# A change to a kernel

A Trainium2 kernel in Tile. Each change is traced through the code before it is run; then its result is given, and at the end why.

## The inputs

From the reference program:

~~~python
kernel_name = 'mk_conv_seq_d1_conv_nchw512_10f044'
def setup_inputs(seed: int = 0):
    np.random.seed(seed)
    _w = jnp.asarray
    def _rec_inputs():
        import jax
        import jax.numpy as jnp
        _gk = jax.random.key(seed)
        x = 7.22e-05 + 1 * jax.random.normal(jax.random.fold_in(_gk, 1), (16, 512, 32, 32), jnp.float32)
        return x
    x = _rec_inputs()
    def _L0_conv_setup():
        import jax, jax.numpy as jnp
        import numpy as np
        NUM_HEADS = 4
        NUM_GROUPS = 8
        EPS = 1e-05
        key = jax.random.key(seed)
        ks = jax.random.split(key, 4)
        b, c, h, w = (16, 512, 32, 32)
        x = jax.random.normal(ks[0], (b, c, h, w), dtype=jnp.float32)
        norm_gamma = jnp.ones((c,), dtype=jnp.float32)
        norm_beta = jnp.zeros((c,), dtype=jnp.float32)
        qkv_w = jax.random.normal(ks[1], (3 * c, c), dtype=jnp.float32) * c ** (-0.5)
        qkv_b = jnp.zeros((3 * c,), dtype=jnp.float32)
        proj_w = jax.random.normal(ks[2], (c, c), dtype=jnp.float32) * c ** (-0.5)
        proj_b = jnp.zeros((c,), dtype=jnp.float32)
        return {'x': x, 'norm_gamma': norm_gamma, 'norm_beta': norm_beta, 'qkv_w': qkv_w, 'qkv_b': qkv_b, 'proj_w': proj_w, 'proj_b': proj_b}
    _L0_conv_all = _L0_conv_setup()
    _L0_conv_in = {k: v for k, v in _L0_conv_all.items() if k in ('norm_gamma', 'norm_beta', 'qkv_w', 'qkv_b', 'proj_w', 'proj_b', )}
    del _L0_conv_all
    return {
        "x": x,
        "L0_conv_norm_gamma": _L0_conv_in["norm_gamma"],
        "L0_conv_norm_beta": _L0_conv_in["norm_beta"],
        "L0_conv_qkv_w": _L0_conv_in["qkv_w"],
        "L0_conv_qkv_b": _L0_conv_in["qkv_b"],
        "L0_conv_proj_w": _L0_conv_in["proj_w"],
        "L0_conv_proj_b": _L0_conv_in["proj_b"],
    }
~~~

## The kernel

This version passes the check below. Parts that the changes do not touch are left out, as marked.

~~~python
import heapq
import math
from contextlib import ExitStack, nullcontext
import concourse.bass as bass
import concourse.tile as tile
from concourse import mybir
from concourse.bass import ds, ts
from concourse.masks import make_identity
from concourse._compat import with_exitstack
F32 = mybir.dt.float32
F32R = mybir.dt.float32r
I32 = mybir.dt.int32
AF = mybir.ActivationFunctionType
ALU = mybir.AluOpType
AX = mybir.AxisListType
P = 128
HEADS = 4
GROUPS = 8
EPS = 1e-5
BLK = 32
HALF = 512
C12 = 4096.0
DOWN = 1.0 - 2.0**-13
UP = 1.0 + 1.0 / C12
SEED = -C12 / (C12 + 1.0)
LIMIT = 1e20
def plain(t):
    return t.bitcast(F32)
class Norm:
    def __init__(self, nc, gn, ps, avg, neghalf, gamma, beta, ncc, n, tags=("acc", "acc")):
        self.tags = tags
        self.nc, self.gn, self.ps, self.avg, self.neghalf = nc, gn, ps, avg, neghalf
        self.gamma, self.beta, self.ncc, self.n = gamma, beta, ncc, n
        self.pin = lambda ins: ins
    def chunk(self, mv, x, c):
        for step in self.chunk_steps(mv, x, c):
            step()
    def chunk_steps(self, mv, x, c):
        nc = self.nc
        st = self.gn.tile([P, self.n // HALF, 6], F32, tag="st", name="st")
        def half(h):
            return nc.vector.bn_stats(st[:, h, :], x[:, ts(h, HALF)])
        def whole():
            return nc.vector.bn_aggr(mv[:, c, :], st.rearrange("p h s -> p (h s)"))
        return [lambda h=h: half(h) for h in range(self.n // HALF)] + [whole]
    def group(self, mv, first=0):
        for step in self.group_steps(mv, first):
            step()
        return self.result
    def group_steps(self, mv, first=0, sign=1.0):
        nc, gn, k = self.nc, self.gn, mv.shape[1]
        t = {}
        def tile_(n):
            t[n] = gn.tile([P, k], F32, tag=n, name=n)
            return t[n]
        def bank(n):
            tag = self.tags[n == "pv"]
            t[n] = self.ps.tile([P, HALF], F32, tag=tag, name=n)[:, :k]
            return t[n]
        def scale():
            ins = nc.vector.tensor_mul(tile_("sc"), t["rstd"], self.gamma[:, first : first + k])
            self.result = t["mu"], t["sc"]
            return ins
        return [
            lambda: nc.tensor.matmul(bank("pm"), self.avg, mv[:, :, 0], start=True, stop=True),
            lambda: nc.vector.tensor_sub(tile_("d"), mv[:, :, 0], t["pm"]),
            lambda: nc.vector.tensor_mul(tile_("d2"), t["d"], t["d"]),
            lambda: nc.vector.tensor_add(tile_("vv"), t["d2"], mv[:, :, 1]),
            lambda: nc.vector.tensor_scalar_mul(tile_("mu"), t["pm"], sign),
            lambda: nc.tensor.matmul(bank("pv"), self.avg, t["vv"], start=True, stop=True),
            lambda: nc.vector.tensor_scalar_add(tile_("ve"), t["pv"], EPS),
            lambda: nc.gpsimd.tensor_tensor(
                tile_("rstd"), t["ve"], self.neghalf[:, :k], ALU.pow
            ),
            scale,
        ]
    def shift(self, mu, sc, first=0):
        nc, k = self.nc, mu.shape[1]
        t = self.gn.tile([P, k], F32, tag="t", name="t")
        self.pin(nc.vector.tensor_mul(t, mu, sc))
        sh = self.gn.tile([P, k], F32, tag="sh", name="sh")
        self.pin(nc.vector.tensor_sub(sh, self.beta[:, first : first + k], t))
        return sh
    def apply(self, xn, x, sc, sh, c, on_scalar):
        i = slice(c, c + 1)
        if on_scalar:
            return self.nc.scalar.activation(
                xn, x, AF.Identity, bias=sh[:, i], scale=sc[:, i]
            )
        return self.nc.vector.tensor_scalar(xn, x, sc[:, i], sh[:, i], ALU.mult, ALU.add)
@with_exitstack
def attention_block(
    ctx: ExitStack,
    tc: tile.TileContext,
    x: bass.AP,
    gamma: bass.AP,
    beta: bass.AP,
    qkv_wT: bass.AP,
    qk_b: bass.AP,
    v_b: bass.AP,
    proj_wT: bass.AP,
    proj_b: bass.AP,
    out: bass.AP,
):
    nc = tc.nc
    B, C, N = x.shape
    NCC = C // P
    NH2 = N // HALF
    NB = N // P
    GC = C // GROUPS
    SCALE = 1.0 / math.sqrt(C // HEADS)
    assert C // HEADS == P and P % GC == 0 and GC % 32 == 0 and NCC == 4 and NH2 == 2
    dims = (B, C, N, NCC, NH2, NB, GC, SCALE)
    const = ctx.enter_context(tc.tile_pool(name="const", bufs=1))
    avg = const.tile([P, P], F32, name="avg")
    neghalf = const.tile([P, NCC], F32, name="neghalf")
    gamma_sb = const.tile([P, NCC], F32, name="gamma_sb")
    beta_sb = const.tile([P, NCC], F32, name="beta_sb")
    qkb_sb = const.tile([P, 2 * NCC], F32, name="qkb_sb")
    vb_sb = const.tile([P, NCC], F32, name="vb_sb")
    projb_sb = const.tile([P, NCC], F32, name="projb_sb")
    flag = const.tile([1, 1], I32, name="flag")
    consts = (avg, neghalf, gamma_sb, beta_sb, qkb_sb, vb_sb, projb_sb)
    sources = (gamma, beta, qkv_wT, qk_b, v_b, proj_wT, proj_b)
    with ExitStack() as fast:
        fast_path(fast, tc, x, sources, out, consts, flag, dims)
    redo = nc.values_load(flag[0:1, 0:1], min_val=0, max_val=1,
                          skip_runtime_bounds_check_because="a comparison's result: 0 or 1")
    with tc.If(redo > 0, label="redo"):
        with ExitStack() as general:
            general_path(general, tc, x, sources, out, consts, dims)
class Job:
    def __init__(self, name, needs, first, second, finish, passes, whole=False):
        self.name, self.needs, self.whole = name, needs, whole
        self.first, self.second, self.finish = first, second, finish
        self.behind, self.hold, self.lets_go, self.over, self.held = None, False, False, False, None
        self.cost = 0.857 * passes if whole else 3 * 0.227 * passes
AHEAD = 2
BANKS = 8
LAG = 4
SPLIT = (1,)
NEGATIVE = (0, 2, 3)
UNITS = tuple((2 * j + half + 2, ("w", j, half)) for j in range(8) for half in range(2)), (
    (4, ("w", 0, 0)), (5, ("w", 0, 1)), (6, ("w", 2, 0)), (7, ("w", 2, 1)),
    (8, ("w", 3, 0)), (9, ("w", 3, 1)), (9, ("d", 1, 0)), (9, ("s", 1, 0)),
    (10, ("d", 1, 1)), (10, ("s", 1, 1)),
    (11, ("w", 4, 0)), (12, ("w", 4, 1)), (13, ("h", 1, 0)), (13, ("h", 1, 1)),
    (14, ("w", 5, 0)), (15, ("w", 5, 1)), (16, ("w", 6, 0)), (17, ("w", 6, 1)),
    (18, ("w", 7, 0)), (19, ("w", 7, 1)),
)
ENDS = [{kind_j for _, kind_j in units[:2]} for units in UNITS], [
    {kind_j for _, kind_j in units[-2:]} for units in UNITS]
SUM_COST = 0.857 - len(SPLIT) / 8 * (0.857 - 3 * 0.227)
ORDERS = ((1, 4, 6, 2, 5, 7, 3), (1, 6, 7, 5, 4, 3, 2))
TOGETHER = ((1,), (6,), (7, 5), (4, 3), (2,))
CHAIN = (1, 6, 5, 3)
BEFORE = {p: (-1.0 / UP) ** i for i, p in enumerate(CHAIN)}
AFTER = {p: (-UP) ** i for i, p in enumerate(CHAIN)}
ADDS_TO = {1: ("c11",), 2: ("c11",), 6: ("c21",), 7: ("c21", "c22"), 4: ("c21",), 5: ("c22",),
           3: ("c12",)}
FACTOR_A = {1: "a11", 2: "a12", 3: "s4", 4: "a22", 5: "s1", 6: "s2", 7: "s3"}
FACTOR_B = {1: "b11", 2: "b21", 3: "b22", 4: "t4", 5: "t1", 6: "t2", 7: "t3"}
SUMS_A = (("s1", "+", "a21", "a22"), ("s2", "-", "s1", "a11"), ("s3", "-", "a11", "a21"),
          ("s4", "-", "a12", "s2"))
SUMS_B = {"t1": ("b12", "b11"), "t2": ("b22", "t1"), "t3": ("b22", "b12"), "t4": ("t2", "b21")}
def fast_path(ctx, tc, x, sources, out, consts, flag, dims):
    nc = tc.nc
    B, C, N, NCC, NH2, NB, GC, SCALE = dims
    gamma, beta, qkv_wT, qk_b, v_b, proj_wT, proj_b = sources
    avg, neghalf, gamma_sb, beta_sb, qkb_sb, vb_sb, projb_sb = consts
    DRAM, PSUM = bass.MemoryType.DRAM, bass.MemoryType.PSUM
    KAPPA = SCALE * UP**3
    KC = NCC // 2
    one = ctx.enter_context(tc.tile_pool(name="one", bufs=1))
    big = ctx.enter_context(tc.tile_pool(name="big", bufs=37))
    lpool = ctx.enter_context(tc.tile_pool(name="l", bufs=1))
    vpool = ctx.enter_context(tc.tile_pool(name="v", bufs=NB - len(SPLIT)))
    wpool = ctx.enter_context(tc.tile_pool(name="w", bufs=6))
    ypool = ctx.enter_context(tc.tile_pool(name="y", bufs=5))
    gn = ctx.enter_context(tc.tile_pool(name="gn", bufs=2))
    dpool = ctx.enter_context(tc.tile_pool(name="rows", bufs=4, space=DRAM))
    kept = ctx.enter_context(tc.tile_pool(name="kept", bufs=1, space=DRAM))
    ps = ctx.enter_context(tc.tile_pool(name="ps", bufs=1, space=PSUM))
    banks_in_turn = list(range(BANKS))
    def new_bank(name, hold=False):
        k = banks_in_turn.pop(0)
        if not hold:
            banks_in_turn.append(k)
        return ps.tile([P, HALF], F32, tag=f"acc{k}", name=name), k
    def let_go(k):
        banks_in_turn.append(k)
    latest = {}
    def pin(ins):
        latest[ins.ins.engine] = tc.keep_in_program_order(ins)
        return ins
    act, dve, pool, sp, pe = nc.scalar, nc.vector, nc.gpsimd, nc.sync, nc.tensor
    def whole_tile(name, dtype=F32):
        return big.tile([P, N], dtype, tag="big", name=name)
    def upper(h, a, on_scalar=False):
        if on_scalar:
            pin(act.mul(h, a, DOWN))
        else:
            pin(dve.tensor_scalar_mul(h, a, DOWN))
    done = set()
    def parts(key, a, side, on_scalar=False):
        t = [whole_tile(f"{'_'.join(map(str, key))}_{i}", F32R) for i in range(3)]
        return t, part_steps(t, a, side, on_scalar, key)
    def part_steps(t, a, side, on_scalar, key):
        h, s, r = t
        hf, sf = plain(h), plain(s)
        def last():
            pin(dve.scalar_tensor_tensor(r, sf, -C12, hf, ALU.mult, ALU.add))
            done.add(key)
        if side == "x":
            return [
                lambda: upper(h, a(), on_scalar),
                lambda: pin(dve.tensor_sub(s, a(), hf)),
                last,
            ]
        return [
            lambda: upper(h, a(), on_scalar),
            lambda: pin(dve.scalar_tensor_tensor(s, hf, UP, a(), ALU.mult, ALU.subtract)),
            last,
        ]
    kept_w, full_w, wt, raw_w = {}, {}, {}, {}
    for key in ([("qk", p, g) for p in ORDERS[0] for g in range(2)]
                + [(k, i) for k in ("v", "proj") for i in range(NCC)]):
        n = "kept_" + "_".join(map(str, key))
        kept_w[key] = kept.tile([P, 3 * HALF], F32, tag=n, name=n)
    def new_w(b, key):
        t = wpool.tile([P, 3 * HALF], F32R, tag="w", name=f"w_{b}_{'_'.join(map(str, key))}")
        wt[b, key] = [t[:, ts(i, HALF)] for i in range(3)]
        return plain(t)
    def load_w(b, key):
        pin(sp.dma_start(new_w(b, key), kept_w[key]))
        done.add(("w", b, key))
    def load_raw(key, t, eng=None):
        site, m = key
        raw_w[key] = t
        if site == "v":
            pin((eng or sp).dma_start(t, qkv_wT[ts(m, P), 2 * C : 3 * C]))
        else:
            pin((eng or sp).dma_start(
                t.rearrange("p (c n) -> p c n", c=NCC),
                proj_wT.rearrange("(c p) n -> p c n", p=P)[:, :, ts(m, P)],
            ))
        done.add(("raw", key))
    def load_factors(g, eng=None):
        src = qkv_wT.rearrange("(c p) n -> p c n", p=P)
        t = [whole_tile(f"blocks_{g}_{i}") for i in range(4)]
        for i, name in enumerate(("a11", "a12", "a21", "a22", "s1", "s2", "s3", "s4")):
            raw_w[name, g] = t[i // 2][:, ts(i % 2, HALF)]
            if i < 4:
                for w in range(2):
                    m = w * HEADS + 2 * g + i // 2
                    pin((eng or sp).dma_start(
                        raw_w[name, g][:, ts(w, KC * P)].rearrange("p (c n) -> p c n", c=KC),
                        src[:, ds(KC * (i % 2), KC), ts(m, P)],
                    ))
    def factor_sums(g):
        def sum_(to, sign, i, j):
            f = dve.tensor_add if sign == "+" else dve.tensor_sub
            pin(f(raw_w[to, g], raw_w[i, g], raw_w[j, g]))
        def scale(p):
            t = raw_w[FACTOR_A[p], g]
            pin(act.mul(t, t, BEFORE[p]))
        return ([lambda s=s: sum_(*s) for s in SUMS_A]
                + [lambda p=p: scale(p) for p in CHAIN[1:]])
    def make_w(b, key, on_scalar=True):
        full_w[b, key] = new_w(b, key)
        source = (FACTOR_A[key[1]], key[2]) if key[0] == "qk" else key
        return part_steps(wt[b, key], lambda: raw_w[source], "w", on_scalar, ("w", b, key))
    def keep_w(b, key):
        pin(pool.dma_start(kept_w[key], full_w.pop((b, key))))
    begun, in_chain = set(), {}
    raw_b, part_b, qkr, qp, kp, vs, os_, op = {}, {}, {}, {}, {}, {}, {}, {}
    def qk_job(b, p, pair):
        g, w = divmod(pair, 2)
        key, name = ("qk", p, g), FACTOR_B[p]
        def a(k, c):
            return wt[b, key][k][:, ts(w * KC + c, P)]
        def moving(k, c):
            return part_b[b, name][k][:, ts(c, HALF)]
        def first():
            return [(a(1, c), moving(2, c)) for c in range(KC)]
        def second():
            return [(a(k, c), moving(k // 2, c)) for c in range(KC) for k in (0, 2)]
        def finish(bank):
            if (b, w, 2 * g) not in qkr:
                for h in (2 * g, 2 * g + 1):
                    qkr[b, w, h] = whole_tile(f"qk_{b}_{w}_{h}")
            scale = AFTER.get(p, -1.0 if p == 4 else 1.0)
            for name in ADDS_TO[p]:
                row, half = int(name[1]) - 1, int(name[2]) - 1
                c = qkr[b, w, 2 * g + row][:, ts(half, HALF)]
                m = w * HEADS + 2 * g + row
                if (b, pair, name) not in begun:
                    begun.add((b, pair, name))
                    if p == 7:
                        pin(dve.tensor_scalar_add(c, bank, qkb2[:, m : m + 1]))
                        continue
                    pin(act.activation(c, bank, AF.Identity, bias=qkb2[:, m : m + 1],
                                       scale=scale))
                elif abs(scale) == 1.0:
                    (pin(dve.tensor_add(c, c, bank)) if scale > 0 else
                     pin(dve.tensor_sub(c, c, bank)))
                else:
                    pin(dve.scalar_tensor_tensor(c, bank, scale, c, ALU.mult, ALU.add))
            done.add(("qk", b, p, pair))
        job = Job(("qk", b, p, pair), [("w", b, key), ("xp", b, name)], first, second, finish, KC)
        i = CHAIN.index(p) if p in CHAIN else -1
        if i >= 0:
            job.hold, job.lets_go = True, i == len(CHAIN) - 1
            job.behind = in_chain.get((b, pair))
            in_chain[b, pair] = job
        return job
    def whole_qk_job(b, w, h, half):
        m = w * HEADS + h
        def second():
            return [(raw_w[f"a{h % 2 + 1}{c // KC + 1}", h // 2][:, ts(w * KC + c % KC, P)],
                     x_of(b, c, half)) for c in range(NCC)]
        def finish(bank):
            if half == 0:
                qkr[b, w, h] = whole_tile(f"qk_{b}_{w}_{h}")
            pin(act.activation(qkr[b, w, h][:, ts(half, HALF)], bank, AF.Identity,
                               bias=qkb2[:, m : m + 1], scale=1.0 / UP))
            done.add(("qkw", b, w, h, half))
        return Job(("qkw", b, w, h, half), [("xn", b, c, half) for c in range(NCC)], None, second,
                   finish, NCC, True)
    again = {}
    def load_again(b, m, half):
        t = again[b, m, half] = ypool.tile([P, HALF], F32, tag="y", name=f"y_{b}_{m}_{half}")
        pin(pool.dma_start(t, x[b, ts(m, P), ts(half, HALF)]))
    def proj_job(b, m, half):
        i = ts(half, HALF)
        key = ("proj", m)
        def w(k, c):
            return wt[b + 1, key][k][:, ts(c, P)]
        def first():
            return [(w(1, c), op[b, c][2][:, i]) for c in range(NCC)]
        def second():
            return [(w(k, c), op[b, c][k // 2][:, i]) for c in range(NCC) for k in (0, 2)]
        def finish(bank):
            assert ("pb", m) in done
            t = again.pop((b, m, half))
            pin(dve.scalar_tensor_tensor(t, bank, pb2[:, m : m + 1], t, ALU.add, ALU.add))
            pin((sp if b == B - 1 else pool).dma_start(out[b, ts(m, P), i], t))
        return Job(("proj", b, m, half), [("w", b + 1, key)] + [("op", b, c) for c in range(NCC)],
                   first, second, finish, NCC)
    def v_job(b, j):
        whole = b == 0
        def w(k, c):
            return wt[b, ("v", c)][k]
        def block(c):
            return f"b{c // KC + 1}{j // (NB // 2) + 1}"
        i = lambda c: ds(c % KC * HALF + j % (NB // 2) * P, P)
        def first():
            return [(part_b[b, block(c)][2][:, i(c)], w(1, c)) for c in range(NCC)]
        def second():
            if whole:
                return [(raw_b[b, block(c)][:, i(c)], raw_w["v", c]) for c in range(NCC)]
            return [(part_b[b, block(c)][k // 2][:, i(c)], w(k, c))
                    for c in range(NCC) for k in (0, 2)]
        def finish(bank):
            if whole:
                vs[b, j] = (vpool.tile([P, C], F32, tag="vp00" if j in SPLIT else "v",
                                       bufs=1 if j in SPLIT else None, name=f"v_{b}_{j}"))
                pin(act.copy(vs[b, j], bank))
            elif j in SPLIT:
                vp[b, j] = [vpool.tile([P, C], F32R, tag=f"vp{SPLIT.index(j)}{i}", bufs=1,
                                       name=f"vp_{b}_{j}_{i}") for i in range(3)]
                vs[b, j] = whole_tile(f"v_{b}_{j}")[:, :C]
                pin(act.mul(vs[b, j], bank, UP))
                z = start["v", b, NB - 1] - 4
                spread(z, z + 6, part_steps(vp[b, j], lambda: vs[b, j], "w", True, ("vp", b, j)))
            else:
                vs[b, j] = vpool.tile([P, C], F32, tag="v", name=f"v_{b}_{j}")
                pin(act.mul(vs[b, j], bank, -UP if j in NEGATIVE else 1.0))
        half = j // (NB // 2)
        needs = [("xn", b, c, half) for c in range(NCC)] if whole else [
            k for c in range(NCC) for k in (("w", b, ("v", c)), ("xp", b, block(c)))]
        return Job(("v", b, j), needs, first, second, finish, NCC, whole)
    pt, tot, po, bank_of, ep, vp = {}, {}, {}, {}, {}, {}
    def score_job(b, h, j, half):
        i = ts(half, HALF)
        def finish(bank):
            if half == 0:
                pt[b, h, j] = whole_tile(f"p_{b}_{h}_{j}")
            pin(act.activation(pt[b, h, j][:, i], bank, AF.Exp, scale=KAPPA))
        def first():
            return [(kp[b, h][1][:, ts(j, P)], qp[b, h][2][:, i])]
        def second():
            return [(kp[b, h][k][:, ts(j, P)], qp[b, h][k // 2][:, i]) for k in (0, 2)]
        return Job(("att", b, h, j, half), [("qp", b, h), ("kp", b, h)], first, second, finish, 1)
    def split_exponentials(b, h, j):
        ep[b, h, j], steps = parts(("ep", b, h, j), lambda: pt[b, h, j], "x", True)
        return steps
    def sum_up(b, h, kind, j, half):
        i = ts(half, HALF)
        unit = b, h, kind, j, half
        first, last = (unit[2:] in ends[b > 0] for ends in ENDS)
        if first:
            po[half], bank_of[half] = new_bank(f"po_{b}_{h}_{half}", True)
        def add(w, m, stop=False):
            pin(pe.matmul(po[half], w, m, start=first, stop=stop, skip_group_check=True))
        if kind == "w":
            add(vs[b, j][:, ts(h, P)], pt[b, h, j][:, i], last)
        elif kind == "s":
            pin(act.mul(po[half], po[half], SEED))
        else:
            assert {("ep", b, h, j), ("vp", b, j)} <= done, unit
            for k in (1,) if kind == "d" else (0, 2):
                add(vp[b, j][k][:, ts(h, P)], ep[b, h, j][2 if k == 1 else k // 2][:, i])
        if last:
            if half == 0:
                os_[b, h] = whole_tile(f"o_{b}_{h}")
            pin(act.copy(os_[b, h][:, i], po[half]))
            let_go(bank_of[half])
            done.add(("o", b, h, half))
    def running_sum(b, h, j):
        if j == 0:
            return
        t = pt[b, h, j]
        if j == 1:
            tot[b, h] = whole_tile(f"tot_{b}_{h}")
            pin(dve.tensor_add(tot[b, h], pt[b, h, 0], t))
        else:
            pin(dve.tensor_add(tot[b, h], tot[b, h], t))
        if j == NB - 1 and (b, h) != (B - 1, HEADS - 1):
            denominators(b, h)
    spans = one.tile([BLK, B * HEADS], F32, name="spans")
    rinv = {}
    def sums_over_keys(b, h):
        turned = whole_tile(f"tt_{b}_{h}")
        pin(dve.transpose(turned, tot.pop((b, h))))
        part = lpool.tile([P, N // BLK], F32, tag="part", name=f"part_{b}_{h}")
        pin(dve.tensor_reduce(part, turned.rearrange("p (c m) -> p c m", m=BLK), AX.X, ALU.add))
        l = lpool.tile([BLK, 4, BLK], F32, tag="l", name=f"l_{b}_{h}")
        pin(dve.tensor_add(l[:, 0, :], part[ts(0, BLK), :], part[ts(1, BLK), :]))
        pin(dve.tensor_add(l[:, 1, :], part[ts(2, BLK), :], part[ts(3, BLK), :]))
        pin(dve.tensor_add(l[:, 2, :], l[:, 0, :], l[:, 1, :]))
        return l
    def span(b, h, l, r):
        worst = lpool.tile([BLK, BLK], F32, tag="worst", name=f"worst_{b}_{h}")
        i = b * HEADS + h
        pin(dve.scalar_tensor_tensor(
            worst, l, 1.0, r, ALU.mult, ALU.max, accum_out=spans[:, i : i + 1]
        ))
    def denominators(b, h):
        l = sums_over_keys(b, h)
        pin(dve.transpose(l[:, 3, :], l[:, 2, :]))
        r = lpool.tile([BLK, BLK], F32, tag="r", bufs=2, name=f"r_{b}_{h}")
        pin(dve.reciprocal(r, l[:, 3, :]))
        row = dpool.tile([1, N], F32, tag="row", name=f"row_{b}_{h}")
        pin(pool.dma_start(row.rearrange("o (c i) -> (o c) i", i=BLK), r))
        span(b, h, l[:, 3, :], r)
        rinv[b, h] = whole_tile(f"rinv_{b}_{h}")
        pin(pool.dma_start(rinv[b, h], row.to_broadcast((P, N))))
    def divide(b, h):
        o = os_[b, h]
        assert {("o", b, h, 0), ("o", b, h, 1)} <= done
        pin(dve.scalar_tensor_tensor(o, o, UP**2 if b else UP, rinv.pop((b, h)), ALU.mult, ALU.mult))
        done.add(("o", b, h))
    norm = {}
    def x_of(b, c, half):
        return raw_b[b, f"b{c // KC + 1}{half + 1}"][:, ts(c % KC, HALF)]
    def load_x(b, c, half, eng=None):
        name = f"b{c // KC + 1}{half + 1}"
        if (b, name) not in raw_b:
            raw_b[b, name] = whole_tile(f"x_{b}_{name}")
        pin((eng or pool).dma_start(x_of(b, c, half), x[b, ts(c, P), ts(half, HALF)]))
    def chunk_steps(b, c):
        if c == 0:
            norm[b] = gn.tile([P, NCC, 2], F32, tag="mv", name=f"mv_{b}")
        mv = norm[b]
        st = gn.tile([P, NH2, 6], F32, tag="st", name=f"st_{b}_{c}")
        def half(i):
            pin(dve.bn_stats(st[:, i, :], x_of(b, c, i)))
        def both():
            pin(dve.bn_aggr(mv[:, c, :], st.rearrange("p h s -> p (h s)")))
        return [lambda i=i: half(i) for i in range(NH2)] + [both]
    def group_steps(b, k=None):
# ... lines 483 to 485 left out
        def small(name):
            t[name] = gn.tile([P, n], F32, tag=f"{name}{n}", name=f"{name}_{b}_{k.start}")
            return t[name]
        def bank(name, columns):
            a = new_bank(f"{name}_{b}_{k.start}")[0][:, :n]
            t[name] = a
            pin(pe.matmul(a, avg, columns, start=True, stop=True))
        def about():
            mv = norm[b]
            pin(dve.tensor_sub(small("d"), mv[:, k, 0], t["pm"]))
            pin(dve.tensor_mul(small("d2"), t["d"], t["d"]))
            pin(dve.tensor_add(small("vv"), t["d2"], mv[:, k, 1]))
            pin(dve.tensor_copy(small("mu"), t["pm"]))
        def root():
            pin(dve.tensor_scalar_add(small("ve"), t["pv"], EPS))
            pin(pool.tensor_tensor(small("rstd"), t["ve"], neghalf[:, :n], ALU.pow))
        def scale():
            pin(dve.tensor_mul(small("sc"), t["rstd"], gamma_sb[:, k]))
            pin(dve.tensor_mul(small("t"), t["mu"], t["sc"]))
            pin(dve.tensor_sub(small("sh"), beta_sb[:, k], t["t"]))
            for c in range(n):
                norm[b, k.start + c] = t["sc"][:, c : c + 1], t["sh"][:, c : c + 1]
# ... lines 508 to 510 left out
    def normalise(b, c, half, on_scalar=False):
        sc, sh = norm[b, c]
        t = x_of(b, c, half)
        if on_scalar:
            pin(act.activation(t, t, AF.Identity, bias=sh, scale=sc))
        else:
            pin(dve.tensor_scalar(t, t, sc, sh, ALU.mult, ALU.add))
        done.add(("xn", b, c, half))
    def x_sum(b, name):
        i, j = (raw_b[b, k] for k in SUMS_B[name])
        raw_b[b, name] = whole_tile(f"x_{b}_{name}")
        pin(dve.tensor_sub(raw_b[b, name], i, j))
    def x_parts(b, name, on_scalar=False):
        if name[0] == "b":
            row, half = int(name[1]) - 1, int(name[2]) - 1
            assert all(("xn", b, KC * row + c, half) in done for c in range(KC))
        part_b[b, name], steps = parts(("xp", b, name), lambda: raw_b[b, name], "x", on_scalar)
        return steps
    def qk_parts(b, h, on_scalar=False):
        if b == 0 and h < 2:
            assert all(("qkw", b, w, h, i) in done for w in range(2) for i in range(NH2)), (b, h)
        else:
            pairs = [h // 2 * 2 + w for w in range(2)]
            assert all(("qk", b, p, pair) in done for p in ORDERS[b > 0] for pair in pairs), (b, h)
        qp[b, h], first = parts(("qp", b, h), lambda: qkr[b, 0, h], "x", on_scalar)
        kp[b, h], second = parts(("kp", b, h), lambda: qkr[b, 1, h], "w", on_scalar)
        return [s for two in zip(first, second) for s in two]
    def o_parts(b, h, on_scalar=False):
        assert ("o", b, h) in done
        op[b, h], steps = parts(("op", b, h), lambda: os_[b, h], "x", on_scalar)
        return steps
    names = []
    for b in range(B):
        names += [("v", b, j) for j in range(NB)]
        if b == 0:
            whole = [("qkw", b, w, h, half)
                     for h in range(2) for w in range(2) for half in range(NH2)]
            split = [("qk", b, p, pair) for p in ORDERS[0] for pair in (2, 3)]
            names += whole[:4]
            for i in range(4):
                names += [whole[4 + i], split[i]]
            names += split[4:]
        else:
            names += [("qk", b, p, pair) for ps_ in TOGETHER for pair in range(NCC) for p in ps_]
        if b:
            names += [("proj", b - 1, m, half) for m in range(NCC) for half in range(NH2)]
        names += [("att", b, h, j, half)
                  for h in range(HEADS) for j in range(NB) for half in range(NH2)]
    make = {"v": v_job, "qkw": whole_qk_job, "qk": qk_job, "proj": proj_job, "att": score_job}
    jobs = [make[n[0]](*n[1:]) for n in names]
    begins, now = [], 0.0
    for job in jobs:
        begins.append(now)
        now += job.cost + (SUM_COST if job.name[0] == "att" else 0.0)
    begins.append(now)
    start = dict(zip(names, begins))
    needed = {n: begins[max(0, i - AHEAD)] for i, n in enumerate(names)}
    tasks, count = [], [0]
    def at(time, step):
        count[0] += 1
        heapq.heappush(tasks, (time, count[0], step))
    def spread(a, z, steps):
        for i, s in enumerate(steps):
            at(a + (z - a) * i / len(steps), s)
    def lazily(make_steps, n, *args):
        held = []
        def step(i):
            if i == 0:
                held.extend(make_steps(*args))
                assert len(held) == n, (len(held), n)
            held[i]()
        return [lambda i=i: step(i) for i in range(n)]
    def run_tasks(until):
        while tasks and tasks[0][0] <= until:
            heapq.heappop(tasks)[2]()
    def head(b, h):
        if h < HEADS:
            return start["att", b, h, 0, 0]
        return start["v", b + 1, 0] if b + 1 < B else begins[-1]
    FETCH = 9.0
# ... lines 591 to 612 left out
    at(-60, lambda: [load_raw(("v", c), ypool.tile([P, HALF], F32, tag="y", name=f"rv0_{c}"))
                     for c in range(NCC)])
    at(-50, lambda: load_factors(0))
    at(-45, lambda: load_factors(1))
    first_qk = start["qk", 0, ORDERS[0][0], 2]
    need_sum = {4: ("t1", "t2", "t4"), 7: ("t3",)}
    steps, late = [], []
    for i, p in enumerate(ORDERS[0]):
        to = steps if i < 5 else late
        to += [lambda n=n: x_sum(0, n) for n in need_sum.get(p, ())]
# ... lines 623 to 630 left out
    steps = factor_sums(0)
    for i, p in enumerate(ORDERS[0]):
        steps += lazily(make_w, 3, 0, ("qk", p, 0))
        steps.append(lambda p=p: keep_w(0, ("qk", p, 0)))
# ... lines 635 to 637 left out
    def last_loads():
        t = raw_w["last"] = whole_tile("last_w")[:, :C]
        pin(sp.dma_start(t, proj_wT[ts(HEADS - 1, P), :]))
        for m in range(NCC):
            last_x[m] = whole_tile(f"last_x_{m}")
            pin(pool.dma_start(last_x[m], x[B - 1, ts(m, P), :]))
    for b in range(B):
# ... lines 645 to 669 left out
        if b == 0:
            z = start["qk", b, ORDERS[0][0], 2]
            spread(z + 1, z + 9, lazily(qk_parts, 6, b, 0, True))
            z = start["att", b, 0, 0, 0]
            spread(z + 3, z + 14, lazily(qk_parts, 6, b, 1, True))
        else:
            z = start["qk", b, ORDERS[1][-1], 3] + 3
            spread(z, z + 8, lazily(qk_parts, 6, b, 0, True))
            spread(z + 8, z + 16, lazily(qk_parts, 6, b, 1, True))
# ... lines 679 to 690 left out
        else:
            a = start["qk", b + 1, ORDERS[1][1], 2]
            z = start["proj", b, 0, 0] - 4
            for h in range(HEADS):
# ... lines 695 to 700 left out
    pb2 = one.tile([P, NCC], F32, name="pb2")
    def projection_bias(m):
        a = new_bank(f"pb_{m}")[0][:, :1]
        for c in range(NCC):
            pin(pe.matmul(a, raw_w["proj", m][:, ts(c, P)], vb_sb[:, c : c + 1],
                          start=(c == 0), stop=(c == NCC - 1)))
        pin(dve.tensor_add(pb2[:, m : m + 1], a, projb_sb[:, m : m + 1]))
        done.add(("pb", m))
    qkb2 = one.tile([P, 2 * NCC], F32, name="qkb2")
    def qk_biases():
        pin(dve.tensor_scalar_mul(qkb2, qkb_sb, 1.0 / UP))
    at(3.0, qk_biases)
    primer = one.tile([BLK, 1], F32, name="primer")
    ones = one.tile([BLK, 1], F32, name="ones")
# ... lines 715 to 726 left out
    run_tasks(-5.0)
    first_v = jobs[: NB // 2]
    for job in first_v:
        job.bank, job.held = new_bank(f"first_{job.name[2]}", True)
    stats = [chunk_steps(0, c) for c in range(NCC)]
    groups = [group_steps(0, slice(c, c + 1)) for c in range(NCC)]
    def values(c, some):
        for job in some:
            w, m = job.second()[c]
            pin(pe.matmul(job.bank, w, m, start=(c == 0), stop=(c == NCC - 1)))
    def warm(n):
        for _ in range(n):
            pin(pe.matmul(idle, avg, avg, start=True, stop=True))
    idle, idle_bank = new_bank("idle", True)
    idle = idle[:, :P]
    warm(14)
    for s in stats[0]:
        s()
    nothing = lambda: None
    for c in range(NCC):
        more = stats[c + 1] if c + 1 < NCC else [nothing] * 3
        steps, early = groups[c], max(0, c - 2)
        if c < 2:
            fill = [lambda: warm(3 * c), lambda: warm(2 + 5 * c)]
        else:
            fill = [lambda j=j: values(c - 2, first_v[j : j + 1]) for j in range(2)]
        fill[0]()
        steps[0]()
        more[0]()
        steps[1]()
        fill[1]()
        more[1]()
        steps[2]()
        steps[3]()
        more[2]()
        steps[4]()
        for half in range(NH2):
            normalise(0, c, half, True)
        if c >= 2:
            values(c - 2, first_v[2:])
    values(NCC - 2, first_v)
    values(NCC - 1, first_v)
    run_tasks(-1.0)
    for job in first_v:
        job.finish(job.bank)
        let_go(job.held)
    let_go(idle_bank)
    def ready(job):
        missing = [k for k in job.needs if k not in done]
        assert not missing, (job.name, missing)
    def emit_first(job):
        name = "acc_" + "_".join(map(str, job.name))
        if job.behind:
            job.bank, job.held = job.behind.bank, job.behind.held
        else:
            job.bank, job.held = new_bank(name, job.hold)
        if job.whole:
            return
        ready(job)
        products = job.first()
        for i, (w, m) in enumerate(products):
            pin(pe.matmul(job.bank, w, m, start=(i == 0 and not job.behind),
                          stop=(i == len(products) - 1), skip_group_check=True))
        pin(act.mul(job.bank, job.bank, SEED))
    def emit_second(job):
        ready(job)
        products = job.second()
        for i, (w, m) in enumerate(products):
            pin(pe.matmul(job.bank, w, m, start=(job.whole and i == 0),
                          stop=(i == len(products) - 1), skip_group_check=True))
        job.finish(job.bank)
        job.over = True
        if job.lets_go:
            let_go(job.held)
    waiting, summing = [], []
    def catch_up(n):
        while waiting and waiting[0][0] <= n:
            sum_up(*waiting.pop(0)[1])
        while summing and summing[0][0] <= n:
            b, h, j = summing.pop(0)[1]
            if b and j in SPLIT:
                for step in split_exponentials(b, h, j):
                    step()
            running_sum(b, h, j)
    emitted = len(first_v)
    run_tasks(begins[emitted])
    for n, job in enumerate(jobs):
        if n < len(first_v):
            continue
        kind = job.name[0]
        ahead = 1 if kind in ("v", "proj") else AHEAD
        while (emitted < len(jobs) and emitted <= n + ahead
               and (jobs[emitted].behind is None or jobs[emitted].behind.over)):
            emit_first(jobs[emitted])
            emitted += 1
        emit_second(job)
        catch_up(n if kind == "att" else n + LAG)
        if kind == "att":
            b, h, j, half = job.name[1:]
            if (j, half) == (0, 0):
                waiting.extend((n + late, (b, h, *unit)) for late, unit in UNITS[b > 0])
            if half == 1:
                summing.append((n + 1, job.name[1:4]))
        run_tasks(begins[n + 1])
    b = B - 1
    run_tasks(begins[-1] - 1)
    last_w = raw_w["last"]
    catch_up(len(jobs) + LAG)
    h = HEADS - 1
    l = sums_over_keys(b, h)
    every = lpool.tile([P, BLK], F32, tag="part", name="every")
    pin(dve.reciprocal(every[:BLK], l[:, 2, :]))
    for q in range(1, P // BLK):
        pin(dve.tensor_copy(every[ts(q, BLK)], every[:BLK]))
    inv = whole_tile("rinv_last")
    for half in range(NH2):
        i, k = ts(half, HALF), HALF // BLK
        pin(dve.transpose(
            inv[:, i], every[:, ts(half, k)].unsqueeze(2).to_broadcast([P, k, BLK])
        ))
        o = os_[b, h][:, i]
        pin(dve.scalar_tensor_tensor(o, o, UP, inv[:, i], ALU.mult, ALU.mult))
    span(b, h, l[:, 2, :], every[:BLK])
    total = lpool.tile([BLK, BLK], F32, tag="total", name="total")
    row = lpool.tile([BLK, BLK], F32, tag="total_row", name="total_row")
    all_ = gn.tile([1, 1], F32, tag="fine", name="fine")
    pin(dve.memset(total, 0.0))
    pin(dve.tensor_reduce(total[:, :1], spans, AX.X, ALU.add))
    pin(dve.transpose(row, total))
    pin(dve.tensor_reduce(all_, row[:1], AX.X, ALU.add))
    pin(dve.tensor_scalar(flag, all_, LIMIT, 0.0, ALU.is_le, ALU.is_equal))
    outputs = [(m, half) for half in range(NH2) for m in range(NCC)]
    banks = {}
    def last_first(m, half):
        name = f"last_{m}_{half}"
        a = banks[m, half] = new_bank(name)[0]
        for c in range(h):
            pin(pe.matmul(a, wt[B, ("proj", m)][1][:, ts(c, P)],
                          op[b, c][2][:, ts(half, HALF)], start=(c == 0), stop=(c == h - 1),
                          skip_group_check=True))
        pin(act.mul(a, a, SEED))
    def last_second(m, half):
        for c in range(h):
            for k in (0, 2):
                pin(pe.matmul(banks[m, half], wt[B, ("proj", m)][k][:, ts(c, P)],
                              op[b, c][k // 2][:, ts(half, HALF)], start=False, stop=False,
                              skip_group_check=True))
    last_first(*outputs[0])
    for i, (m, half) in enumerate(outputs):
        if i + 1 < len(outputs):
            last_first(*outputs[i + 1])
        last_second(m, half)
    for i, (m, half) in enumerate(outputs):
        a, k = banks[m, half], ts(half, HALF)
        pin(pe.matmul(a, last_w[:, ts(m, P)], os_[b, h][:, k], start=False, stop=True,
                      skip_group_check=True))
        t = last_x[m][:, k]
        pin(dve.scalar_tensor_tensor(t, a, pb2[:, m : m + 1], t, ALU.add, ALU.add))
        pin((sp, act)[i % 2].dma_start(out[b, ts(m, P), k], t))
    for engine, ins in list(latest.items()):
        with tc.issue_after(ins.ins):
            tc.mark_branch_hint_location("redo", hint="LikelyTaken", engines=[engine])
def general_path(ctx, tc, x, sources, out, consts, dims):
    nc = tc.nc
    B, C, N, NCC, NH2, NB, GC, SCALE = dims
    qkv_wT, proj_wT = sources[2], sources[5]
    avg, neghalf, gamma_sb, beta_sb, qkb_sb, vb_sb, projb_sb = consts
    pool = ctx.enter_context(tc.tile_pool(name="g_one", bufs=1))
    work = ctx.enter_context(tc.tile_pool(name="g_two", bufs=2))
    rows = ctx.enter_context(tc.tile_pool(name="g_rows", bufs=NB))
    ps_s = ctx.enter_context(tc.tile_pool(name="g_ps_s", bufs=1, space=bass.MemoryType.PSUM))
    ps_t = ctx.enter_context(tc.tile_pool(name="g_ps_t", bufs=2, space=bass.MemoryType.PSUM))
    ps_a = ctx.enter_context(tc.tile_pool(name="g_ps_a", bufs=2, space=bass.MemoryType.PSUM))
    ident = pool.tile([P, P], F32, name="ident")
    make_identity(nc, ident)
    wqkv = [pool.tile([P, 3 * C], F32, name=f"gw_{c}") for c in range(NCC)]
    wproj = [pool.tile([P, C], F32, name=f"gwp_{c}") for c in range(NCC)]
    for c in range(NCC):
        nc.gpsimd.dma_start(wqkv[c], qkv_wT[ts(c, P), :])
        nc.gpsimd.dma_start(wproj[c], proj_wT[ts(c, P), :])
    norm = Norm(nc, work, ps_a, avg, neghalf, gamma_sb, beta_sb, NCC, N)
    def product(lhs, rhs):
        acc = ps_a.tile([P, HALF], F32, tag="acc", name="g_acc")
        for c in range(NCC):
            nc.tensor.matmul(acc, lhs(c), rhs(c), start=(c == 0), stop=(c == NCC - 1))
        return acc
    with tc.For_i(0, B, 1) as b:
        xs = [pool.tile([P, N], F32, name=f"gx_{c}") for c in range(NCC)]
        xn = [pool.tile([P, N], F32, name=f"gxn_{c}") for c in range(NCC)]
        vs = [pool.tile([P, C], F32, name=f"gv_{j}") for j in range(NB)]
        q = [pool.tile([P, N], F32, name=f"gq_{w}") for w in range(2)]
        o = [pool.tile([P, N], F32, name=f"go_{h}") for h in range(HEADS)]
        mv = work.tile([P, NCC, 2], F32, tag="mv", name="g_mv")
        for c in range(NCC):
            nc.gpsimd.dma_start(xs[c], x[ds(b, 1), ts(c, P), :].rearrange("b p n -> (b p) n"))
            norm.chunk(mv, xs[c], c)
        mu, sc = norm.group(mv)
        sh = norm.shift(mu, sc)
        for c in range(NCC):
            norm.apply(xn[c], xs[c], sc, sh, c, True)
        for j in range(NB):
            acc = product(lambda c: xn[c][:, ts(j, P)], lambda c: wqkv[c][:, 2 * C : 3 * C])
            nc.scalar.copy(vs[j], acc)
        for h in range(HEADS):
            for w in range(2):
                i = w * HEADS + h
                for half in range(NH2):
                    acc = product(
# ... lines 935 to 939 left out
            l = work.tile([P, NB], F32, tag="l", name="g_l")
            ps = []
            for pair in range(NB // 2):
                s = ps_s.tile([P, 2, N], F32, tag="s", name="g_s")
# ... lines 944 to 949 left out
                nmax = work.tile([P, 2], F32, tag="nmax", name="g_nmax")
                nc.vector.tensor_reduce(nmax, s, AX.X, ALU.max, negate=True)
                nc.scalar.mul(nmax, nmax, SCALE)
                for i in range(2):
                    p = rows.tile([P, N], F32, tag="p", name="g_p")
# ... lines 955 to 959 left out
            rinv = work.tile([P, NB], F32, tag="rinv", name="g_rinv")
            nc.vector.reciprocal(rinv, l)
            for qb, p in enumerate(ps):
                nc.scalar.activation(p, p, AF.Identity, scale=rinv[:, qb : qb + 1])
                pT = work.tile([P, NB, P], F32, tag="pT", name="g_pT")
                for g in range(NB // 4):
                    t = ps_t.tile([P, 4, P], F32, tag="t", name="g_t")
# ... lines 967 to 969 left out
                acc = ps_a.tile([P, HALF], F32, tag="acc", name="g_po")
                for j in range(NB):
                    nc.tensor.matmul(
                        acc[:, :P], vs[j][:, ts(h, P)], pT[:, j, :],
                        start=(j == 0), stop=(j == NB - 1),
                    )
# ... lines 976 to 978 left out
        for i in range(NCC):
            for half in range(NH2):
                acc = product(lambda c: wproj[c][:, ts(i, P)], lambda c: o[c][:, ts(half, HALF)])
                y = work.tile([P, HALF], F32, tag="y", name="g_y")
# ... lines 983 to 987 left out
def kernel(**inputs):
# ... lines 989 to 991 left out
    def a(name):
        return np.asarray(inputs[name])
    def columns(v):
        return np.ascontiguousarray(v.reshape(-1, 128).T)
# ... lines 996 to 1011 left out
    args = [
        nc.dram_tensor(f"in_{n}", v.shape, mybir.dt.from_np(v.dtype), kind="ExternalInput").ap()
        for n, v in arrays.items()
    ]
    args.append(nc.dram_tensor("out_y", (b, c, h * w), F32, kind="ExternalOutput").ap())
# ... lines 1017 to 1021 left out
~~~

## The check

Each version is built for the chip and then run in the instruction-level simulator with its race detector on. The run must end, and the outputs must be finite and agree with the reference within bounds. A version can fail by a data race, a semaphore race, a deadlock, NaN or inf, wrong values, a read of memory that it has not written, or a refusal by the build. The simulator fills memory that was never written with NaN and refuses most reads of bytes that still belong to an earlier tile. Tile gives a tile its slot at its first write; tiles of one tag take their slots in the order in which the code first writes them, while other ready work may be reordered; a deadlock over slots is found when the kernel is built. The race detector takes semaphore waits and drains, with what follows from them, as order. Queue order serves between TensorE's matmuls and transposes, except in the row-tile case below; on another engine it does not order a compute instruction's write after an earlier compute instruction's read, whatever the distance. It also counts as data races, when nothing orders them, two engines on one PSUM bank and 32-partition quadrant, reads included; two matmuls from different row tiles of one tiling mode into one bank and quadrant; and two Pool instructions in which different Q7 cores both read or both write the same 16 partitions, the cores being counted from each operand's start partition. A wait on an engine's compute instruction covers its earlier compute instructions. Most reads of SBUF or PSUM bytes last written under another tensor's name are refused, padding included.

## Change 1, to the kernel above

~~~diff
--- before.py
+++ after.py
@@ -138,21 +138,21 @@
 AHEAD = 2
 BANKS = 8
 LAG = 4
-SPLIT = (1,)
-NEGATIVE = (0, 2, 3)
+SPLIT = (1, 2)
+NEGATIVE = (0, 3)
 UNITS = tuple((2 * j + half + 2, ("w", j, half)) for j in range(8) for half in range(2)), (
-    (4, ("w", 0, 0)), (5, ("w", 0, 1)), (6, ("w", 2, 0)), (7, ("w", 2, 1)),
-    (8, ("w", 3, 0)), (9, ("w", 3, 1)), (9, ("d", 1, 0)), (9, ("s", 1, 0)),
-    (10, ("d", 1, 1)), (10, ("s", 1, 1)),
-    (11, ("w", 4, 0)), (12, ("w", 4, 1)), (13, ("h", 1, 0)), (13, ("h", 1, 1)),
-    (14, ("w", 5, 0)), (15, ("w", 5, 1)), (16, ("w", 6, 0)), (17, ("w", 6, 1)),
-    (18, ("w", 7, 0)), (19, ("w", 7, 1)),
+    (6, ("w", 0, 0)), (7, ("w", 0, 1)), (8, ("w", 3, 0)), (9, ("w", 3, 1)),
+    (10, ("d", 1, 0)), (10, ("d", 2, 0)), (10, ("s", 1, 0)),
+    (11, ("d", 1, 1)), (11, ("d", 2, 1)), (11, ("s", 1, 1)),
+    (12, ("w", 4, 0)), (13, ("w", 4, 1)), (14, ("h", 1, 0)), (14, ("h", 1, 1)),
+    (15, ("h", 2, 0)), (15, ("h", 2, 1)), (16, ("w", 5, 0)), (17, ("w", 5, 1)),
+    (18, ("w", 6, 0)), (19, ("w", 6, 1)), (20, ("w", 7, 0)), (21, ("w", 7, 1)),
 )
 ENDS = [{kind_j for _, kind_j in units[:2]} for units in UNITS], [
     {kind_j for _, kind_j in units[-2:]} for units in UNITS]
 SUM_COST = 0.857 - len(SPLIT) / 8 * (0.857 - 3 * 0.227)
-ORDERS = ((1, 4, 6, 2, 5, 7, 3), (1, 6, 7, 5, 4, 3, 2))
-TOGETHER = ((1,), (6,), (7, 5), (4, 3), (2,))
+ORDERS = ((1, 4, 6, 2, 5, 7, 3), (1, 6, 7, 5, 3, 4, 2))
+TOGETHER = ((1,), (6,), (7, 5), (3, 4), (2,))
 CHAIN = (1, 6, 5, 3)
 BEFORE = {p: (-1.0 / UP) ** i for i, p in enumerate(CHAIN)}
 AFTER = {p: (-UP) ** i for i, p in enumerate(CHAIN)}
@@ -172,7 +172,7 @@
     KAPPA = SCALE * UP**3
     KC = NCC // 2
     one = ctx.enter_context(tc.tile_pool(name="one", bufs=1))
-    big = ctx.enter_context(tc.tile_pool(name="big", bufs=37))
+    big = ctx.enter_context(tc.tile_pool(name="big", bufs=36))
     lpool = ctx.enter_context(tc.tile_pool(name="l", bufs=1))
     vpool = ctx.enter_context(tc.tile_pool(name="v", bufs=NB - len(SPLIT)))
     wpool = ctx.enter_context(tc.tile_pool(name="w", bufs=6))
@@ -363,7 +363,7 @@
                     for c in range(NCC) for k in (0, 2)]
         def finish(bank):
             if whole:
-                vs[b, j] = (vpool.tile([P, C], F32, tag="vp00" if j in SPLIT else "v",
+                vs[b, j] = (vpool.tile([P, C], F32, tag=f"vp{SPLIT.index(j)}0" if j in SPLIT else "v",
                                        bufs=1 if j in SPLIT else None, name=f"v_{b}_{j}"))
                 pin(act.copy(vs[b, j], bank))
             elif j in SPLIT:
~~~

### Trace

1. Hunks in order.
 - `SPLIT = (1, 2)`, `NEGATIVE = (0, 3)`: which value blocks use three-part products, and which plain ones carry `-UP`.
 - `UNITS[1]`: new order and lateness of the PV accumulations in the two `po` banks, b ≥ 1.
 - `ORDERS[1]`, `TOGETHER`: product 3 now comes before product 4. `SUM_COST` follows `len(SPLIT)`, so every planned time moves.
 - `big` goes from 37 to 36 slots of 4 KiB. `vpool` depth `NB - len(SPLIT)` goes from 7 to 6.
 - The tag of a split block at b = 0 becomes `vp{SPLIT.index(j)}0`.

2. Space. `v` tiles are P x 512 fp32, 2 KiB per partition. Before: 7 of tag "v" and 3 of tags vp00..vp02, 20 KiB. After: 6 and 6 (vp00..vp02, vp10..vp12), 24 KiB. `big` loses 4 KiB. The sum is unchanged, so the build's space limit is not a new question.

3. Tags at b = 0. Does `v_0_2` have its own slot? `SPLIT.index(2)` is 1, so it takes vp10; `v_0_1` takes vp00. The six others (0, 3, 4, 5, 6, 7) fill "v" exactly. With the old literal "vp00", blocks 1 and 2 would have shared one slot while both were live; the f-string closes that. At b = 1, vp00 and vp10 are written by `part_steps` at `start["v", b, NB - 1] - 4`, after head 3 of b = 0 has read them: the largest lateness there is 17, and `catch_up(n + LAG)` at n0+16 reaches 20.

4. Arithmetic of the PV sum. SEED = -C/(C+1) = -1/UP. Before "s" the bank holds w0, w3, d1, d2. Plain blocks present at the seed must be `-UP * v`, giving v after it: `NEGATIVE = (0, 3)` fits. After the seed come w4, h1, h2, w5, w6, w7 with scale 1.0. Split blocks have `vs = UP * bank` for both 1 and 2, with parts made in mode "w" against exponentials in mode "x". The small product is linear, so two of them may share one seed multiply. d2 before the single "s" and h2 after it is the required place. The values agree.

5. First and last units. `ENDS` takes `units[:2]` = w0 halves 0, 1 and `units[-2:]` = w7 halves 0, 1. The start flag is on w0 of each half, stop and copy on w7. For half 1, "s" at 11 follows d1 and d2 of half 1 in the list. TensorE accumulates after the ScalarE multiply with `start=False`; the Trainium skill (PSUM page) says ScalarE writes leave the written bits alone, so bits set by w and d remain and h adds. The multiply and matmuls share a bank under one tensor name, and Tile orders them.

6. Are the parts made before use? For head start n0, `summing` gets (n0+2j+2). j = 1 splits at n0+4, j = 2 at n0+6. d2 runs at n0+10, h2 at n0+15. The assertion on `("ep", b, h, 2)` holds. `("vp", b, 2)`: v jobs cost 2.724 each, v7 starts about 19 after v0; the steps run from 15 to about 19, while v2 finishes near 8, so `spread` is never behind itself. All are done long before the attention jobs. Score data: w4 at 12 reads pt4 written by jobs 8 and 9; w7 at 20, 21 reads pt7 from jobs 14, 15.

7. Does the queue of `waiting` stay sorted and hold at most two banks? Old head's last unit is n0+21; the next head's first is n0+16+6 = n0+22. Each `po` is let go at 20 or 21 before the new one at 22 and 23. For the last head of a batch, the first v job (n0+16) reaches 20 and the second (n0+17) reaches 21. Formerly the largest was 19, so one job was enough; now `("o", b, 3, 1)` is recorded one v job later. `divide` asserts it; its time is in left-out lines, so whether that margin suffices cannot be read. Its input `rinv` comes from a DRAM round trip begun at n0+16, so an immediate divide is unlikely.

8. "v" slots at the batch edge. `v_{b+1}_0` is written at job n0+16 in the slot of `v_b_0`, whose last read is at n0+7. Then `v_{b+1}_3` at n0+19 replaces `v_b_3`, read last at n0+9; `v_{b+1}_4` at n0+20 replaces `v_b_4`, read at n0+13; `v_{b+1}_7` at n0+23 replaces `v_b_7`, read at n0+21, which was traced at job n0+17. No write precedes its release in program order. The vp tiles are rewritten later than all h units.

9. Product order 3, 4. Chain 1, 6, 5, 3: job 3 of pair 0 follows 5 of pair 0 by six places (7p1, 5p1, 7p2, 5p2, 7p3, 5p3 between), so `behind.over` holds. Bank counts: four held by the chain, four in turn, as before; 3 now frees its bank sooner. `ADDS_TO`: 3 begins c12 with `AFTER[3]`; 4 adds to c21, begun by 6, with -1. Independent, so the swap keeps values. `ORDERS[1][1]` stays 6 and `[-1]` stays 2, so printed task times keep their anchors. The schedule of x parts and weights is left out; `needs` asserts both.

10. Slots of `big`, now 36, with ep2 adding three tiles. Printed lifetimes for a middle head at n0+10: ep1 3, ep2 3, pt4 and pt5 2, tot 1, current q/k parts 6, next head's parts 6, later qkr 2 to 4, next x 4, earlier o 1 to 2, rinv or transpose 1 to 2: about 29 to 33. At n0+14 the two r parts are free (last read at 11) and pt6, pt7 arrive: similar. Last batch, head 2: q/k parts 12, ep 6, pt 2 to 4, tot 1, earlier o 1 to 2, rinv or transpose 1 to 2, last_x and last_w 5: about 28 to 32.

11. In the qk phase: qkr 8, os/op 4 to 12, b21, b22, t parts 3 each, raw sums: about 29 to 33. `vs[b, 2]` adds one tile in the v phase, where exponentials are gone. These sums stay within 36, yet x loads and `last_loads` are placed by left-out lines. Batch 0 with eight block tiles also lost one slot and is not fully countable.

12. Weighing. Values, bank order, tags and v slots close from the printed lines. The riskiest new accesses are the ep2 tiles in a smaller `big`; the release by h2 at n0+15 closes them as far as they can be counted. The remaining risk is a slot deadlock found at build, next an assertion about `divide`. Forecast: the version is expected to pass.

Verdict before the run: it passes the check (chance of passing: 66 in 100).

### Result

The version deadlocked.

~~~text
DeadlockException: Deadlock detected!
Tile last_3_1_23401 (needed by I-23402, InstMatmult from kernel.py::864) is waiting for a slot of tag 'acc7' of pool 'ps' (bufs=1); all of that tag's slots are held by last_0_0_23330.
If the tiles on a line above must be live at the same time, raise bufs= for their tag or give some of them another tag.
  line 1017, in kernel: with tile.TileContext(nc) as tc:
~~~

## Trying a fix

The message says that `last_3_1`, the eighth output in `outputs`, wants `acc7`, which `last_0_0`, the first, still holds. All eight stay live until the closing matmuls, so `banks_in_turn` must hold eight banks; here it holds seven. The last head's scores start at job n0 = len(jobs) - 16. Its final drain, `catch_up(len(jobs) + LAG)`, reaches n0+20, but change 1 moved `("w", 7, 1)` from lateness 19 to 21. No v job follows the last batch, so that unit is never emitted: `let_go` is missed for `po[1]`, and half 1 of the last `os_` stays unwritten. The final drain must cover every lateness in `UNITS`. Taking it from the table there leaves earlier batch edges alone, where the second v job reaches 21.

~~~diff
--- before.py
+++ after.py
@@ -832,5 +832,5 @@
     run_tasks(begins[-1] - 1)
     last_w = raw_w["last"]
-    catch_up(len(jobs) + LAG)
+    catch_up(len(jobs) + max(late for late, _ in UNITS[b > 0]))
     h = HEADS - 1
     l = sums_over_keys(b, h)
~~~

The final drain now reaches n0+37, beyond 21, so `po[1]` is copied and its bank returns: eight banks for eight outputs. Everything before that call is emitted as before, and the failing build had already passed its Python assertions. Only one matmul and one copy are added, with no new tile. A hidden race or a slot fault after the old stopping point remains possible, but the printed lines show none; a pass is likely. Chance of passing: 88 in 100.

The patched version passed the check.

The run confirms the final drain as the fault, and the patch cures it; the patched version was not run on a chip. It emits the one leftover unit and adds no order beyond what that unit needs, and it gives up no part of the change. The bound now follows the table. The other printed call, `catch_up(n if kind == "att" else n + LAG)`, needs no mending, since later jobs or the final drain take what it leaves.

## Why change 1 failed

Work deferred by a lateness is emitted only when some `catch_up` bound reaches it, and a `po` bank, popped with `hold=True`, returns only when its last unit runs. In the old kernel the largest lateness, 19, lay inside the final bound, n0+20, with one to spare. Earlier batches are protected by the jobs that follow them; after its last job the last batch has only that one call.

On a chip. The build stops while the instructions are being ordered, so no program exists and nothing reaches a chip.

The trace in hindsight. Step 7 went wrong: "For the last head of a batch, the first v job (n0+16) reaches 20 and the second (n0+17) reaches 21." It saw that one extra job was now required, but assumed that every batch has a next one. No step followed the last batch past its last score job.

Step 12 looked for a slot deadlock in `big`, while it lay in `ps`. Its statement that "bank order" closes from the printed lines is false, since the printed tail shows the bank that is never let go. The "Values" of that statement do not close either: the last unit of half 1 of the last head is never emitted, so that half of its `os_` tile is not written. Step 7's worry about `divide` did not come true: the patched version keeps the same timing there and passes the check.

Step 9 also miscounts: job 3 of pair 0 follows job 5 of pair 0 by seven places, with six jobs between; its conclusion stands. Step 1 overstates that "every planned time moves": `SUM_COST` is added only for "att" jobs, so the planned starts up to the first attention job of batch 0 stay as they were.

To carry over. When a change raises the largest lateness in a table of deferred work, compare it with the bound of the final drain for the last batch, where no later jobs flush the rest, and count the banks that unflushed work still holds.
